# A change to a kernel

A Trainium2 kernel in raw Bass. Each change is traced through the code before it is run; then its result is given, and at the end why.

## The inputs

From the reference program:

~~~python
kernel_name = 'mk_seq_postln_d1_jaxref_r8_d99791'
_drawn_inputs = setup_inputs
def setup_inputs(seed: int=0):
    np.random.seed(seed)
    _w = jnp.asarray
    def _L0_attn_setup():
        import jax, jax.numpy as jnp
        import numpy as np
        D_MODEL = 128
        N_HEADS = 16
        HEAD_DIM = D_MODEL // N_HEADS
        SCALE = HEAD_DIM ** (-0.5)
        MIN_VAL = jnp.finfo(jnp.float32).min
        def _split_heads(y):
            B, T, _ = y.shape
            return y.reshape(B, T, N_HEADS, HEAD_DIM).transpose(0, 2, 1, 3)
        key = jax.random.key(seed)
        ks = jax.random.split(key, 7)
        B, T = (1, 256)
        s = D_MODEL ** (-0.5)
        return {'x': jax.random.normal(ks[0], (B, T, D_MODEL), dtype=jnp.float32), 'Wq': jax.random.normal(ks[1], (D_MODEL, D_MODEL), dtype=jnp.float32) * s, 'Wk1': jax.random.normal(ks[2], (D_MODEL, D_MODEL), dtype=jnp.float32) * s, 'Wk2': jax.random.normal(ks[3], (D_MODEL, D_MODEL), dtype=jnp.float32) * s, 'Wv': jax.random.normal(ks[4], (D_MODEL, D_MODEL), dtype=jnp.float32) * s, 'Wo': jax.random.normal(ks[5], (D_MODEL, D_MODEL), dtype=jnp.float32) * s, 'lambda_logit': jnp.zeros((N_HEADS,), dtype=jnp.float32)}
    _L0_attn_in = _L0_attn_setup()
    def _L0_ffn_setup():
        import jax, jax.numpy as jnp
        import numpy as np
        E = 8
        K = 2
        D = 128
        H = 4 * D
        EPS = 1e-05
        TEMP = 1.5
        key = jax.random.key(seed)
        ks = jax.random.split(key, 6)
        B, T = (2, 256)
        x = jax.random.normal(ks[0], (B, T, D), dtype=jnp.float32)
        gamma = jnp.ones((D,), dtype=jnp.float32)
        beta = jnp.zeros((D,), dtype=jnp.float32)
        router_w = jax.random.normal(ks[1], (E, D), dtype=jnp.float32) * 0.02
        W1 = jax.random.normal(ks[2], (E, D, H), dtype=jnp.float32) * 0.02
        W2 = jax.random.normal(ks[3], (E, H, D), dtype=jnp.float32) * 0.02
        return {'x': x, 'gamma': gamma, 'beta': beta, 'router_w': router_w, 'W1': W1, 'W2': W2}
    _L0_ffn_in = _L0_ffn_setup()
    _d = {'L0_attn_x': _L0_attn_in['x'], 'L0_attn_Wq': _L0_attn_in['Wq'], 'L0_attn_Wk1': _L0_attn_in['Wk1'], 'L0_attn_Wk2': _L0_attn_in['Wk2'], 'L0_attn_Wv': _L0_attn_in['Wv'], 'L0_attn_Wo': _L0_attn_in['Wo'], 'L0_attn_lambda_logit': _L0_attn_in['lambda_logit'], 'L0_ffn_gamma': _L0_ffn_in['gamma'], 'L0_ffn_beta': _L0_ffn_in['beta'], 'L0_ffn_router_w': _L0_ffn_in['router_w'], 'L0_ffn_W1': _L0_ffn_in['W1'], 'L0_ffn_W2': _L0_ffn_in['W2']}
    _x0 = _d['L0_attn_x']
    _d['L0_attn_x'] = jax.random.normal(jax.random.fold_in(jax.random.key(seed), 1), (8, 512, 128), dtype=_x0.dtype)
    del _x0
    return _d
def setup_inputs(seed=0):
    import zlib
    import numpy as np
    out = dict(_drawn_inputs(seed))
    spreads = {'L0_attn_lambda_logit': (0.0, 0.8), 'L0_ffn_gamma': (1.0, 0.6), 'L0_ffn_beta': (0.0, 0.8)}
    factors = {'L0_ffn_router_w': 8.0, 'L0_ffn_W1': 8.0, 'L0_ffn_W2': 8.0}
    for name, (base, spread) in spreads.items():
        noise = np.random.default_rng([zlib.crc32(name.encode()), seed]).standard_normal(out[name].shape)
        drawn = base * np.exp(spread * noise) if base else spread * noise
        out[name] = jnp.asarray(drawn.astype(out[name].dtype))
    for name, factor in factors.items():
        out[name] = (out[name] * factor).astype(out[name].dtype)
    return out
~~~

## The kernel

This version passes the check below. Parts that the changes do not touch are left out, as marked.

~~~python
import concourse.bass as bass
from concourse import mybir
from contextlib import ExitStack
FP32, BF16 = mybir.dt.float32, mybir.dt.bfloat16
ALU, ACT, AX = mybir.AluOpType, mybir.ActivationFunctionType, mybir.AxisListType
B, T, D = 8, 512, 128
NH, HD = 16, 8
P = 128
# ... lines 9 to 40 stand in the diff
    for name, slot in POST_SLOTS.items():
        put(slot, "post", name)
# ... lines 43 to 49 left out
    slot = FIRST_EXPERT_SLOT
    while tasks:
        for _ in range(min(EXPERT_TASKS[slot % len(EXPERT_TASKS)], len(tasks))):
# ... lines 53 to 56 left out
    for n, slot in enumerate(PREP_SLOTS):
# ... lines 58 to 63 left out
PSUM_TASKS = ("den_T", "out_proj", "xn_T", "logits", "hidden", "expert", "x_T", "proj", "values")
# ... lines 65 to 67 left out
STACK = 3 * len(WINDOWS) * HD
class Signal:
# ... lines 70 to 77 stand in the diff
        def sb(name, shape, dt=FP32):
            return ctx.enter_context(nc.sbuf_tensor(name, shape, dt))
        def pb(name, shape):
            return ctx.enter_context(nc.psum_tensor(name, shape, FP32))
        signals = []
        def signal(name, per_batch, step=1):
            signals.append(Signal(ctx.enter_context(nc.semaphore(name)), per_batch, step))
            return signals[-1]
        ident = sb("ident", [P, P])
        ident_bf = sb("ident_bf", [P, P], BF16)
        causal_bf = sb("causal_bf", [P, P], BF16)
# ... lines 89 to 93 left out
        lam_all = sb("lam_all", [P, NH])
        gamma_col, beta_col = sb("gamma_col", [P, 1]), sb("beta_col", [P, 1])
        wq_sb = sb("wq_sb", [P, 3, P])
        wv_sb, wo_sb = sb("wv_sb", [P, P]), sb("wo_sb", [P, P])
        rw_sb = sb("rw_sb", [P, E])
        w1_sb = sb("w1_sb", [P, E, F])
# ... lines 100 to 102 left out
        parts = sb("parts", [P, 3, 3, T], BF16)
        rest = sb("rest", [P, T])
        v_next = sb("v_next", [P, NT, D])
# ... lines 106 to 129 stand in the diff
        rstd = sb("rstd", [P, 3, NT])
        route_in = sb("route_in", [P, NT, E])
# ... lines 132 to 136 left out
        first = sb("first", [P, 2, NT])
# ... lines 138 to 142 left out
        acc = sb("acc", [P, NT, D])
        y_out = sb("y_out", [P, NT, D])
        scores = pb("scores", [P, 2, 2, 512])
        trans = pb("trans", [P, NT * P])
        heads = pb("heads", [P, T])
# ... lines 148 to 161 left out
        lo_made = signal("lo_made", 3)
        parts_out = signal("parts_out", sum(PARTS_STORED), 16)
# ... lines 164 to 181 stand in the diff
        inv_spread = signal("inv_spread", 1)
        denT_copied = signal("denT_copied", 1)
        attnT_done = signal("attnT_done", 1)
# ... lines 185 to 190 left out
        last_rstd = signal("last_rstd", 1)
        x1_done = signal("x1_done", 1)
        acc_set = signal("acc_set", 1)
# ... lines 194 to 196 left out
        router_exp = signal("router_exp", 1)
# ... lines 198 to 200 left out
        expert_done = signal("expert_done", E * NT)
        y_done = signal("y_done", 1)
        y_stored = signal("y_stored", 1, 16)
        def reader(task):
            name = task[1]
            return {
                "den_T": (denT_copied, 1), "out_proj": (r1_done, 1), "xn_T": (xnT_copied, 1),
                "logits": (logit_step, 2), "x_T": (xT_copied, 1), "values": (v_evacuated, 1),
                "proj": (rest_made, task[2] + 1) if name == "proj" else None,
                "hidden": (hidden_done, NF * task[2] + task[3] + 1) if name == "hidden" else None,
# ... lines 211 to 218 stand in the diff
        wide_bank = {}
        for batches in ({"late": B - 2, "post": B - 1}, {"late": B - 1}):
            for kind, t in order:
# ... lines 222 to 225 left out
        psum_count = {}
# ... lines 227 to 235 left out
        def run(engine, body):
            body(-1, ("prep",))
            body(0, ("attention", "prep"))
            body(1, ("attention", "prep", "post"))
            for b in range(2, B - 1):
                body(b, ("attention", "prep", "post", "late"))
# ... lines 242 to 259 stand in the diff
                    n = b + 1 if task[0] == "prep" else b - 1
                    yield task, n, task_bank(n, task)
# ... lines 262 to 265 left out
        def _(sp):
# ... lines 267 to 275 left out
            def body(b, stages):
# ... lines 277 to 283 left out
                if "prep" in stages:
                    if isinstance(b, int) and b == -1:
                        for dst, src in ((w1_sb[:, :, :], w1.rearrange("e d f -> d e f")),
                                         (w2_sb[:, :, :, :], w2.rearrange("e (n f) d -> f e n d", f=P))):
                            sp.dma_start(dst, src).then_inc(experts_in, 16)
                    for z in range(3):
                        sp.wait_ge(lo_made.sem, lo_made.after(n, z + 1))
                        for g in range(NG):
                            sp.wait_ge(stack_in[g].sem, stack_in[g].after(n - 1, 3 * len(WINDOWS)))
                        for slot, part in enumerate(STORED[:PARTS_STORED[z]]):
# ... lines 294 to 300 stand in the diff
                                sp.dma_start(stack[3 * HD * i:3 * HD * (i + 1), z, g * QUAD:(g + 1) * QUAD, :],
                                             scratch[z, g:NH:NG, slot:slot + 3, :, :].rearrange("h s d t -> (s d) h t"))\
                                  .then_inc(stack_in[g].sem, 16)
                if "late" in stages:
                    sp.wait_ge(y_done.sem, y_done.after(b - 2, 1))
                    sp.dma_start(rows(out, b - 2), y_out[:, :, :]).then_inc(y_stored.sem, 16)
# ... lines 307 to 310 left out
        def _(pool):
# ... lines 312 to 322 left out
            nc.gpsimd.affine_select(out=causal_bf[:, :], in_=causal_bf[:, :], compare_op=ALU.is_ge, fill=MASKED,
                                    base=0, pattern=[[-1, P]], channel_multiplier=1).then_inc(consts_made, 1)
# ... lines 325 to 346 stand in the diff
                            z = task[2]
                            pool.wait_ge(mid_made.sem, mid_made.after(n, z + 1))
                            nc.gpsimd.tensor_tensor(parts[:, z, 2, :], rest[:, :], parts[:, z, 1, :],
                                                    ALU.subtract).then_inc(lo_made.sem, 1)
# ... lines 351 to 363 left out
        @block.scalar
        def _(act):
# ... lines 366 to 391 stand in the diff
                        if name == "x_T":
                            act.wait_ge(psum_of(task).sem, psum_of(task).after(n, psum_count[task]))
                            act.wait_ge(prep_psum.sem, prep_psum.after(n - 1, len(PREP_TASKS)))
                            nc.scalar.activation(xT[:, :], bank[:, :], ACT.Copy).then_inc(xT_copied.sem, 1)
# ... lines 396 to 401 left out
                        if name == "values":
                            act.wait_ge(psum_of(task).sem, psum_of(task).after(n, psum_count[task]))
                            act.wait_ge(v_copied.sem, v_copied.after(n - 1, 1))
                            nc.scalar.activation(v_next[:, :, :], tiles(bank[:, :]), ACT.Copy)\
                                .then_inc(v_evacuated.sem, 1)
                        if name == "den_T":
                            act.wait_ge(psum_of(task).sem, psum_of(task).after(n, psum_count[task]))
# ... lines 409 to 416 stand in the diff
                            act.wait_ge(route_step.sem, route_step.after(n - 1, ROUTE_STEPS))
                            nc.scalar.activation(route_exp[:, :, :], route_in[:, :, :], ACT.Exp, scale=1.0 / TEMP)\
                                .then_inc(router_exp.sem, 1)
# ... lines 420 to 427 left out
        def _(dve):
# ... lines 429 to 450 left out
            def route(b, stages, slot, place):
# ... lines 452 to 482 left out
                if k == 14:
                    i = nc.vector.tensor_tensor(hit[:, 2, :, :], hit[:, 0, :, :], hit[:, 1, :, :], ALU.add)
                if k == 15:
                    i = nc.vector.scalar_tensor_tensor(out=gates[:, :, :], in0=hit[:, 2, :, :], scalar=0.5,
# ... lines 487 to 500 stand in the diff
                        if name == "proj":
                            z = task[2]
                            dve.wait_ge(psum_of(task).sem, psum_of(task).after(n, psum_count[task]))
                            dve.wait_ge(hi_made.sem, hi_made.after(n, z + 1))
                            dve.wait_ge(lo_made.sem, lo_made.after(n, z))
                            nc.vector.scalar_tensor_tensor(out=rest[:, :], in0=bank[:, :],
                                                           scalar=SCALE if z == 0 else 1.0, in1=parts[:, z, 0, :],
                                                           op0=ALU.mult, op1=ALU.subtract).then_inc(rest_made.sem, 1)
# ... lines 509 to 522 stand in the diff
                        if name == "out_proj":
                            dve.wait_ge(psum_of(task).sem, psum_of(task).after(n, psum_count[task]))
# ... lines 525 to 546 left out
                        if name == "hidden":
# ... lines 548 to 550 left out
                            m, used = (n, e - 2) if e >= 2 else (n - 1, e + E - 2)
                            used = ("post", "expert", used, NT - 1)
# ... lines 553 to 556 left out
                        if name == "expert":
                            e, t = task[2], task[3]
                            dve.wait_ge(psum_of(task).sem, psum_of(task).after(n, psum_count[task]))
# ... lines 560 to 565 stand in the diff
                                out=acc[:, t, :], in0=bank[:, 0:D], scalar=gates[:, t, e:e + 1],
                                in1=(acc if e else x1_twice)[:, t, :], op0=ALU.mult, op1=ALU.add).then_inc(expert_done.sem, 1)
                        if name == "norm3":
                            dve.wait_ge(expert_done.sem, expert_done.after(n, NT * E))
                            moments(n, 2, acc)
# ... lines 571 to 611 stand in the diff
                                v_next[:, :, :].rearrange("p t (h d) -> p t h d", d=HD)[:, :, g:NH:NG, :])
                        last.then_inc(v_copied.sem, 1)
            run(dve, body)
        @block.tensor
        def _(pe):
# ... lines 617 to 621 left out
            def side_task(task, n, bank, waits):
# ... lines 623 to 637 left out
                if name == "den_T":
                    pe.wait_ge(inv_spread.sem, inv_spread.after(n, 1))
                    for t in range(NT):
                        last = nc.tensor.transpose(bank[:, t * P:(t + 1) * P],
                                                   inv_wide[:, t, :, :].rearrange("p h d -> p (h d)"), ident[:, :])
                if name == "out_proj":
                    pe.wait_ge(attnT_done.sem, attnT_done.after(n, 1))
                    for t in range(NT):
                        last = nc.tensor.matmul(bank[:, t * P:(t + 1) * P], attnT[:, t * P:(t + 1) * P], wo_sb[:, :],
                                                start=True, stop=True)
                if name == "xn_T":
                    pe.wait_ge(xh_done.sem, xh_done.after(n, 1))
                    for t in range(NT):
                        last = nc.tensor.transpose(bank[:, t * P:(t + 1) * P], xh[:, t, :], ident[:, :])
# ... lines 652 to 665 stand in the diff
                    pe.wait_ge(hidden_done.sem, hidden_done.after(n, NF * (e + 1)))
                    for f in range(NF):
                        last = nc.tensor.matmul(bank[:, 0:D], hT[:, e % 2, f, t * P:(t + 1) * P],
                                                w2_sb[:, e, f, :], start=(f == 0), stop=(f == NF - 1))
                last.then_inc(psum_of(task).sem, 1)
            def bank_waits(b, stages):
                def batch(kind, b):
                    return b + {"prep": 1, "post": -1, "late": -2}[kind]
                last = {}
# ... lines 675 to 681 left out
                for kind, t in order:
# ... lines 683 to 685 left out
                    waits = []
                    for p, m in last.get(number, {}).values():
                        m = min(m, B - 1) if isinstance(m, int) else m
# ... lines 689 to 740 stand in the diff
    import numpy as np
# ... lines 742 to 752 left out
    for name, value in laid.items():
        arrays[f"{name}_dram"] = np.ascontiguousarray(value)
        args.append(nc.dram_tensor(f"{name}_dram", value.shape, FP32, kind="ExternalInput").ap())
    args.append(nc.dram_tensor("o_dram", (B, T, D), FP32, kind="ExternalOutput").ap())
# ... lines 757 to 759 left out
~~~

## The check

Each version is built for the chip and then run in the instruction-level simulator with its race detector on. The run must end, and the outputs must be finite and agree with the reference within bounds. A version can fail by a data race, a semaphore race, a deadlock, NaN or inf, wrong values, a read of memory that it has not written, or a refusal by the build. The simulator fills memory that was never written with NaN and refuses most reads of bytes that still belong to an earlier tile.

## Change 1, to the kernel above

~~~diff
--- before.py
+++ after.py
@@ -9,32 +9,67 @@
 NT = T // P
 E, F = 8, 512
 NF = F // P
+QUAD = 4
+NG = NH // QUAD
 UNITS = NH * NT
-QUAD = 4
-QUADS = UNITS // QUAD
-NG = NH // QUAD
-TILE_ORDER = (1, 0, 2, 3)
+WIDE = 512
 STRIP = P // QUAD
 SCALE = float(HD) ** -0.5
 EPS, TEMP, DENOM_MIN = 1e-5, 1.5, 1e-6
 MASKED = -1e30
 CREDIT = 32
 LAG_EXP = 1
-LAG_DIFF = QUAD + LAG_EXP
-LAG_TRANS = LAG_DIFF + 2
+LAG_DIFF = 3
+LAG_TRANS = 4
 LAG_COPY = LAG_TRANS + 1
-LAG_ABS = LAG_DIFF + 2
-LAG_DEN = LAG_ABS + 2
-LAG_PV = LAG_COPY + QUAD
+LAG_ABS = 4
+LAG_DEN = LAG_ABS + 1
+LAG_PV = LAG_COPY + 1
 LAG_SIDE = 1
+EXP_RING, DIFF_RING = 7, 12
+PAIR_CHUNKS = (((3, 0, 0),), ((2, 0, 0), (0, 0, 384)), ((1, 0, 0), (1, 1, 256)), ((3, 1, 0),), ((2, 1, 0), (0, 1, 384)))
+PLACE_OF_TILE = {3: 0, 2: 1, 0: 2, 1: 3}
+PAIRS = NH // 2
+KINDS = len(PAIR_CHUNKS)
+SLOTS = PAIRS * KINDS
+GROUP = SLOTS // NG
+SUM_SETS = {1: (0, 3, 1), 2: (3, 8, 4), 4: (4, 7, 1)}
+SUM_SET_OF = (0, 0, 1, 2, 2)
+PV_ORDER = (1, 3, 2, 0)
+V_SLOT = 9
+PV_STEPS = ((7, 0, ((1, 0), (1, 1))), (8, 0, ((3, 0), (3, 1))), (9, 0, ((3, 2), (3, 3), (2, 0))),
+            (9, 1, ((2, 1), (2, 2))), (9, 2, ((0, 0),)))
 SIDE = {}
-POST_SLOTS = {"spread": 8, "den_T": 9, "divide": 11, "out_proj": 13, "norm1": 15, "norm2": 18,
-              "xn_T": 19, "logits": 21, "router_exp": 22}
-FIRST_EXPERT_SLOT = 20
-EXPERT_TASKS = (1, 2, 1, 1, 1, 1, 1, 1, 0, 1, 1, 1, 1, 1, 1, 1)
-PREP_SLOTS = (24, 29, 36, 42, 43)
-def tile_of(q):
-    return TILE_ORDER[q % NT]
+POST_SLOTS = {'spread': 6, 'den_T': 7, 'divide': 8, 'out_proj': 10, 'norm1': 11, 'norm2': 13, 'xn_T': 14, 'logits': 15, 'router_exp': 16}
+FIRST_EXPERT_SLOT = 18
+EXPERT_TASKS = (2, 1, 2, 1, 2)
+PREP_SLOTS = (15, 18, 22, 26, 27)
+def units_of(c):
+    pair, kind = divmod(c, KINDS)
+    first = pair * 2 * NT
+    for t, second, col in PAIR_CHUNKS[kind]:
+        yield t, pair, second, col, first + NT * second + PLACE_OF_TILE[t]
+def head_of(pair, second):
+    return NG * (2 * (pair % 2) + second) + pair // 2
+def reductions(c):
+    kind = c % KINDS
+    units = list(units_of(c))
+    if kind == 2:
+        return [(0, 2, 256, units[0][4], NT)]
+    return [(i, 1, (u[0] + 1) * P, u[4], 1) for i, u in enumerate(units)]
+REDUCTIONS = [0]
+EXPS = [0]
+for _c in range(SLOTS):
+    REDUCTIONS.append(REDUCTIONS[-1] + len(reductions(_c)))
+    EXPS.append(EXPS[-1] + 2 * len(list(units_of(_c))))
+SETS = PAIRS * len(SUM_SETS)
+def exps_done(c, k):
+    return EXPS[c] + (EXPS[c + 1] - EXPS[c]) * (k + 1) // 2
+def maxima_done(c, k):
+    return 2 * REDUCTIONS[c] + (REDUCTIONS[c + 1] - REDUCTIONS[c]) * (k + 1)
+def pv_done_for(c):
+    last = {0: 3, 1: 0, 2: 1, 3: 3, 4: 0}[c % KINDS]
+    return c // GROUP * NT + PV_ORDER.index(last) + 1
 def _place():
     def put(slot, *task):
         SIDE.setdefault(slot, []).append(task)
@@ -70,8 +105,7 @@
     def __init__(self, sem, per_batch, step=1):
         self.sem, self.per, self.step = sem, per_batch, step
     def after(self, batch, n):
-        value = (batch * self.per + n) * self.step + CREDIT
-        return max(value, 1) if isinstance(value, int) else value
+        return max((batch * self.per + n) * self.step + CREDIT, 1)
 def build(nc, x, wqT, wk1T, wk2T, wvT, woT, lam, gamma, beta, rwT, w1, w2, out):
     ctx = ExitStack()
     with ctx:
@@ -106,24 +140,24 @@
         v_sb = sb("v_sb", [P, NT, NH, STRIP])
         scratch = nc.dram_tensor("parts_dram", [3, NH, len(STORED), HD, T], BF16).ap()
         stack = sb("stack", [STACK, 3, NH, T], BF16)
-        neg_max = sb("neg_max", [P, 2, QUAD, 2])
-        sums = sb("sums", [P, 4, 2, QUAD])
-        inv_l2 = sb("inv_l2", [P, 2, QUAD])
-        lam_l1 = sb("lam_l1", [P, 2, QUAD])
-        exps = sb("exps", [P, 2, 2, QUAD, T])
-        diff = exps[:, :, 1, :, :]
-        diffT = sb("diffT", [P, 2, QUAD, T])
-        abs_sum = sb("abs_sum", [P, 2, QUAD])
-        guard = sb("guard", [P, QUAD])
-        inv_den = sb("inv_den", [P, NT, NH])
-        inv_wide = sb("inv_wide", [P, NT, NH, HD])
+        neg_max = sb("neg_max", [P, 2, 2, 2])
+        sums = sb("sums", [P, 2, UNITS])
+        inv_l2 = sb("inv_l2", [P, UNITS])
+        lam_l1 = sb("lam_l1", [P, UNITS])
+        exps = sb("exps", [P, EXP_RING, 2, WIDE])
+        diff = exps[:, :, 1, :]
+        diffT = sb("diffT", [P, DIFF_RING, WIDE])
+        abs_sum = sb("abs_sum", [P, UNITS])
+        guard = sb("guard", [P, UNITS])
+        inv_den = sb("inv_den", [P, UNITS])
         denT = sb("denT", [P, T])
         x_res = sb("x_res", [P, NT, D])
         attnT = sb("attnT", [P, T])
         r1 = sb("r1", [P, NT, D])
+        inv_wide = r1[:, :, :].rearrange("p t (h d) -> p t h d", d=HD)
         x1 = sb("x1", [P, NT, D])
         xh = sb("xh", [P, NT, D])
-        xnT = sb("xnT", [P, T])
+        xnT = sb("xnT", [P, 2, T])
         stats = sb("stats", [P, 3, NT, 6])
         mv = sb("mv", [P, 3, NT, 2])
         var_eps = sb("var_eps", [P, 3, NT])
@@ -164,18 +198,18 @@
         stack_in = [signal(f"stack_in{g}", 3 * len(WINDOWS), 16) for g in range(NG)]
         v_evacuated = signal("v_evacuated", 1)
         v_copied = signal("v_copied", 1)
-        score_done = signal("score_done", 2 * UNITS)
-        max_done = signal("max_done", 2 * UNITS)
-        exp_done = signal("exp_done", 2 * UNITS)
-        inv_l2_done = signal("inv_l2_done", QUADS)
-        lam_l1_done = signal("lam_l1_done", QUADS)
+        score_done = signal("score_done", 2 * SLOTS)
+        max_done = signal("max_done", 2 * REDUCTIONS[SLOTS])
+        exp_done = signal("exp_done", EXPS[SLOTS])
+        inv_l2_done = signal("inv_l2_done", SETS)
+        lam_l1_done = signal("lam_l1_done", SETS)
         scaled_done = signal("scaled_done", UNITS)
-        diff_done = signal("diff_done", UNITS)
-        abs_done = signal("abs_done", 2 * QUADS)
-        trans_done = signal("trans_done", UNITS)
-        diffT_copied = signal("diffT_copied", UNITS)
-        pv_done = signal("pv_done", QUADS)
-        den_done = signal("den_done", 2 * QUADS)
+        diff_done = signal("diff_done", SLOTS)
+        abs_done = signal("abs_done", REDUCTIONS[SLOTS])
+        trans_done = signal("trans_done", SLOTS)
+        diffT_copied = signal("diffT_copied", SLOTS)
+        pv_done = signal("pv_done", NG * NT)
+        den_done = signal("den_done", 4)
         res_loaded = signal("res_loaded", 1, 16)
         post_psum = signal("post_psum", 4)
         expert_psum = signal("expert_psum", E * (NF + NT))
@@ -211,8 +245,8 @@
                 "expert": (expert_done, NT * task[2] + task[3] + 1) if name == "expert" else None,
             }[name]
         order = []
-        for slot in range(UNITS):
-            order += [("late", t) for t in SIDE.get(slot + UNITS, []) if t[1] in PSUM_TASKS]
+        for slot in range(SLOTS):
+            order += [("late", t) for t in SIDE.get(slot + SLOTS, []) if t[1] in PSUM_TASKS]
             order += [(t[0], t) for t in SIDE.get(slot, []) if t[1] in PSUM_TASKS]
         bank_of = {t: n % 2 for n, (_, t) in enumerate(order)}
         wide = side + [scores[:, i, k, :] for i in range(2) for k in range(2)]
@@ -242,18 +276,24 @@
             body(B - 1, ("attention", "post", "late"))
             body(B, ("trail", "post", "late"))
             body(B + 1, ("late",))
-        def units(b, stages, slot, lag):
-            u = slot - lag
-            if u >= 0:
-                return [(b, u)] if "attention" in stages else []
-            if "trail" in stages or ("attention" in stages and not (isinstance(b, int) and b == 0)):
-                return [(b - 1, u + UNITS)]
+        def chunks(b, stages, slot, lag):
+            c = slot - lag
+            if c >= 0:
+                return [(b, c)] if "attention" in stages else []
+            if "trail" in stages or ("attention" in stages and b):
+                return [(b - 1, c + SLOTS)]
             return []
+        def ring_e(n, c):
+            return (n * SLOTS + c) % EXP_RING
+        def ring_d(n, c):
+            return (n * SLOTS + c) % DIFF_RING
+        def earlier(n, c, by):
+            return divmod(n * SLOTS + c - by, SLOTS)
         def task_bank(n, task):
             return wide[bank_number(n, task)] if task in bank_of else None
         def side_tasks(b, stages, slot, lag=0):
             if "late" in stages:
-                for task in SIDE.get(slot - lag + UNITS, []):
+                for task in SIDE.get(slot - lag + SLOTS, []):
                     yield task, b - 2, task_bank(b - 2, task)
             for task in SIDE.get(slot - lag, []):
                 if task[0] in stages:
@@ -294,7 +334,7 @@
                             sp.dma_start(scratch[z, :, slot, :, :], parts[:, z, part, :]).then_inc(parts_out.sem, 16)
                     sp.wait_ge(parts_out.sem, parts_out.after(n, sum(PARTS_STORED)))
                     for g in range(NG):
-                        sp.wait_ge(score_done.sem, score_done.after(n - 1, 2 * (g + 1) * QUAD * NT))
+                        sp.wait_ge(score_done.sem, score_done.after(n - 1, 2 * (g + 1) * GROUP))
                         for z in range(3):
                             for i, window in enumerate(WINDOWS):
                                 slot = window if z else 0
@@ -325,22 +365,31 @@
             pool.wait_ge(consts_made, CONSTS - 1)
             nc.gpsimd.tensor_copy(ident_bf[:, :], ident[:, :]).then_inc(consts_made, 1)
             def body(b, stages):
-                for slot in range(UNITS):
-                    for n, u in units(b, stages, slot, LAG_DIFF):
-                        q, j = divmod(u, QUAD)
-                        w = (tile_of(q) + 1) * P
-                        if j == 0:
-                            pool.wait_ge(exp_done.sem, exp_done.after(n, 2 * (u + QUAD)))
-                            nc.gpsimd.tensor_tensor(lam_l1[:, q % 2, :], sums[:, q % 4, 0, :], lam_all[:, q // NT:NH:NG],
-                                                    ALU.mult).then_inc(lam_l1_done.sem, 1)
-                            pool.wait_ge(lam_l1_done.sem, lam_l1_done.after(n, q + 1))
-                            pool.wait_ge(inv_l2_done.sem, inv_l2_done.after(n, q + 1))
-                        nc.gpsimd.tensor_scalar(diff[:, q % 2, j, 0:w], exps[:, q % 2, 1, j, 0:w],
-                                                inv_l2[:, q % 2, j:j + 1], lam_l1[:, q % 2, j:j + 1],
-                                                ALU.mult, ALU.mult).then_inc(scaled_done.sem, 1)
-                        pool.wait_ge(scaled_done.sem, scaled_done.after(n, u + 1))
-                        nc.gpsimd.tensor_tensor(diff[:, q % 2, j, 0:w], diff[:, q % 2, j, 0:w],
-                                                exps[:, q % 2, 0, j, 0:w], ALU.subtract).then_inc(diff_done.sem, 1)
+                for slot in range(SLOTS):
+                    for n, c in chunks(b, stages, slot, LAG_DIFF):
+                        pair, kind = divmod(c, KINDS)
+                        ring = ring_e(n, c)
+                        count = pair * len(SUM_SETS) + SUM_SET_OF[kind] + 1
+                        if kind in (0, 2, 3):
+                            last = [k for k in SUM_SETS if SUM_SET_OF[k] == SUM_SET_OF[kind]][0]
+                            lo, hi, step = SUM_SETS[last]
+                            mine = slice(pair * 2 * NT + lo, pair * 2 * NT + hi, step)
+                            pool.wait_ge(exp_done.sem, exp_done.after(n, EXPS[pair * KINDS + last + 1]))
+                            wide = (hi - lo + step - 1) // step
+                            lam = lam_all[:, head_of(pair, 0):head_of(pair, 1) + 1:NG] if kind == 2 else \
+                                lam_all[:, head_of(pair, kind // 3):head_of(pair, kind // 3) + 1].broadcast_to([P, wide])
+                            nc.gpsimd.tensor_tensor(lam_l1[:, mine], sums[:, 0, mine], lam, ALU.mult)\
+                                .then_inc(lam_l1_done.sem, 1)
+                        pool.wait_ge(lam_l1_done.sem, lam_l1_done.after(n, count))
+                        pool.wait_ge(inv_l2_done.sem, inv_l2_done.after(n, count))
+                        for t, _, _, col, i in units_of(c):
+                            w = (t + 1) * P
+                            nc.gpsimd.tensor_scalar(diff[:, ring, col:col + w], exps[:, ring, 1, col:col + w],
+                                                    inv_l2[:, i:i + 1], lam_l1[:, i:i + 1],
+                                                    ALU.mult, ALU.mult).then_inc(scaled_done.sem, 1)
+                        pool.wait_ge(scaled_done.sem, scaled_done.after(n, EXPS[c + 1] // 2))
+                        nc.gpsimd.tensor_tensor(diff[:, ring, :], diff[:, ring, :], exps[:, ring, 0, :], ALU.subtract)\
+                            .then_inc(diff_done.sem, 1)
                     for task, n, bank in side_tasks(b, stages, slot, 2 * LAG_SIDE):
                         name = task[1]
                         if name == "proj":
@@ -366,26 +415,27 @@
             act.wait_ge(lam_spread, 1)
             nc.scalar.activation(lam_all[:, :], side[0][:, 0:NH], ACT.Exp, scale=-1.0).then_inc(lam_exp, 1)
             def body(b, stages):
-                for slot in range(UNITS):
+                for slot in range(SLOTS):
                     for k in range(2):
-                        for n, u in units(b, stages, slot, LAG_EXP):
-                            q, j = divmod(u, QUAD)
-                            w = (tile_of(q) + 1) * P
+                        for n, c in chunks(b, stages, slot, LAG_EXP):
+                            ring = ring_e(n, c)
+                            m, used = earlier(n, c, EXP_RING)
                             if k == 0:
-                                act.wait_ge(diff_done.sem, diff_done.after(n, u + 1 - 2 * QUAD))
+                                act.wait_ge(diff_done.sem, diff_done.after(m, used + 1))
                             else:
-                                act.wait_ge(trans_done.sem, trans_done.after(n, u + 1 - 2 * QUAD))
-                                act.wait_ge(abs_done.sem, abs_done.after(n, 2 * (q - 2) + j // 2 + 1))
-                            act.wait_ge(max_done.sem, max_done.after(n, 2 * u + k + 1))
-                            nc.scalar.activation(exps[:, q % 2, k, j, 0:w], scores[:, u % 2, k, 0:w],
-                                                 ACT.Exp, bias=neg_max[:, q % 2, j, k:k + 1],
-                                                 accum_out=sums[:, q % 4, k, j:j + 1]).then_inc(exp_done.sem, 1)
-                        for n, u in units(b, stages, slot, LAG_COPY) if k == 0 else ():
-                            q, j = divmod(u, QUAD)
-                            w = (tile_of(q) + 1) * P
-                            act.wait_ge(trans_done.sem, trans_done.after(n, u + 1))
-                            act.wait_ge(pv_done.sem, pv_done.after(n, q - 1))
-                            nc.scalar.activation(diffT[:, q % 2, j, 0:w], trans[:, 0:w], ACT.Copy)\
+                                act.wait_ge(trans_done.sem, trans_done.after(m, used + 1))
+                                act.wait_ge(abs_done.sem, abs_done.after(m, REDUCTIONS[used + 1]))
+                            act.wait_ge(max_done.sem, max_done.after(n, maxima_done(c, k)))
+                            for i, (t, _, _, col, place) in enumerate(units_of(c)):
+                                w = (t + 1) * P
+                                nc.scalar.activation(exps[:, ring, k, col:col + w], scores[:, c % 2, k, col:col + w],
+                                                     ACT.Exp, bias=neg_max[:, c % 2, k, i:i + 1],
+                                                     accum_out=sums[:, k, place:place + 1]).then_inc(exp_done.sem, 1)
+                        for n, c in chunks(b, stages, slot, LAG_COPY) if k == 0 else ():
+                            m, used = earlier(n, c, DIFF_RING)
+                            act.wait_ge(trans_done.sem, trans_done.after(n, c + 1))
+                            act.wait_ge(pv_done.sem, pv_done.after(m, pv_done_for(used)))
+                            nc.scalar.activation(diffT[:, ring_d(n, c), :], trans[:, :], ACT.Copy)\
                                 .then_inc(diffT_copied.sem, 1)
                     for task, n, bank in side_tasks(b, stages, slot):
                         name = task[1]
@@ -409,8 +459,8 @@
                             nc.scalar.activation(denT[:, :], bank[:, :], ACT.Copy).then_inc(denT_copied.sem, 1)
                         if name == "xn_T":
                             act.wait_ge(psum_of(task).sem, psum_of(task).after(n, psum_count[task]))
-                            act.wait_ge(expert_psum.sem, expert_psum.after(n - 1, psum_count[("post", "hidden", E - 1, NF - 1)]))
-                            nc.scalar.activation(xnT[:, :], bank[:, :], ACT.Identity, bias=beta_col[:, 0:1],
+                            act.wait_ge(expert_psum.sem, expert_psum.after(n - 2, psum_count[("post", "hidden", E - 1, NF - 1)]))
+                            nc.scalar.activation(xnT[:, n % 2, :], bank[:, :], ACT.Identity, bias=beta_col[:, 0:1],
                                                  scale=gamma_col[:, 0:1]).then_inc(xnT_copied.sem, 1)
                         if name == "router_exp":
                             act.wait_ge(logit_step.sem, logit_step.after(n, 2))
@@ -487,14 +537,15 @@
                                                        in1=probs[:, :, :], op0=ALU.mult, op1=ALU.mult)
                 i.then_inc(route_step.sem, 1)
             def body(b, stages):
-                for slot in range(UNITS):
+                for slot in range(SLOTS):
                     route(b, stages, slot, 0)
-                    for n, u in units(b, stages, slot, LAG_DEN):
-                        q, j = divmod(u, QUAD)
-                        if j == QUAD - 1:
-                            dve.wait_ge(abs_done.sem, abs_done.after(n, 2 * (q + 1)))
-                            nc.vector.scalar_tensor_tensor(out=guard[:, :], in0=sums[:, q % 4, 0, :], scalar=DENOM_MIN,
-                                                           in1=abs_sum[:, q % 2, :], op0=ALU.mult, op1=ALU.max)\
+                    for n, c in chunks(b, stages, slot, LAG_DEN):
+                        if (c + 1) % (SLOTS // 2) == 0:
+                            i = (c + 1) // (SLOTS // 2)
+                            half = slice((i - 1) * UNITS // 2, i * UNITS // 2)
+                            dve.wait_ge(abs_done.sem, abs_done.after(n, REDUCTIONS[c + 1]))
+                            nc.vector.scalar_tensor_tensor(out=guard[:, half], in0=sums[:, 0, half], scalar=DENOM_MIN,
+                                                           in1=abs_sum[:, half], op0=ALU.mult, op1=ALU.max)\
                                 .then_inc(den_done.sem, 1)
                     for task, n, bank in side_tasks(b, stages, slot, LAG_SIDE):
                         name = task[1]
@@ -509,14 +560,17 @@
                             dve.wait_ge(rest_made.sem, rest_made.after(n, z + 1))
                             nc.vector.tensor_copy(parts[:, z, 1, :], rest[:, :]).then_inc(mid_made.sem, 1)
                         if name == "spread":
-                            dve.wait_ge(den_done.sem, den_done.after(n, 2 * QUADS))
+                            dve.wait_ge(den_done.sem, den_done.after(n, 4))
                             dve.wait_ge(post_psum.sem, post_psum.after(n - 1, psum_count[("post", "den_T")]))
-                            nc.vector.tensor_copy(inv_wide[:, :, :, :],
-                                                  inv_den[:, :, :].unsqueeze(3).broadcast_to([P, NT, NH, HD]))\
-                                .then_inc(inv_spread.sem, 1)
+                            by_head = inv_den[:, :].rearrange("p (g k s) -> p k g s", g=NG, s=NT)
+                            for t in range(NT):
+                                last = nc.vector.tensor_copy(
+                                    inv_wide[:, t, :, :].rearrange("p (k g) d -> p k g d", g=NG),
+                                    by_head[:, :, :, PLACE_OF_TILE[t]].unsqueeze(3).broadcast_to([P, QUAD, NG, HD]))
+                            last.then_inc(inv_spread.sem, 1)
                         if name == "divide":
                             dve.wait_ge(denT_copied.sem, denT_copied.after(n, 1))
-                            dve.wait_ge(pv_done.sem, pv_done.after(n, QUADS))
+                            dve.wait_ge(pv_done.sem, pv_done.after(n, NG * NT))
                             nc.vector.scalar_tensor_tensor(out=attnT[:, :], in0=heads[:, :], scalar=-1.0,
                                                            in1=denT[:, :], op0=ALU.mult, op1=ALU.mult)\
                                 .then_inc(attnT_done.sem, 1)
@@ -560,6 +614,7 @@
                             if e == 0:
                                 dve.wait_ge(route_step.sem, route_step.after(n, ROUTE_STEPS))
                                 dve.wait_ge(acc_set.sem, acc_set.after(n, 1))
+                                dve.wait_ge(y_done.sem, y_done.after(n - 1, 1))
                             else:
                                 dve.wait_ge(expert_done.sem, expert_done.after(n, NT * (e - 1) + t + 1))
                             nc.vector.scalar_tensor_tensor(
@@ -571,41 +626,44 @@
                         if name == "finish":
                             dve.wait_ge(y_stored.sem, y_stored.after(n - 1, 1))
                             normalise(n, 2, y_out, acc).then_inc(y_done.sem, 1)
-                    for n, u in units(b, stages, slot, LAG_DIFF):
-                        q, j = divmod(u, QUAD)
-                        if j:
-                            continue
-                        dve.wait_ge(exp_done.sem, exp_done.after(n, 2 * (u + QUAD)))
-                        dve.wait_ge(diff_done.sem, diff_done.after(n, u - QUAD))
-                        nc.vector.reciprocal(inv_l2[:, q % 2, :], sums[:, q % 4, 1, :]).then_inc(inv_l2_done.sem, 1)
+                    for n, c in chunks(b, stages, slot, LAG_EXP + 1):
+                        pair, kind = divmod(c, KINDS)
+                        if kind in SUM_SETS:
+                            lo, hi, step = SUM_SETS[kind]
+                            mine = slice(pair * 2 * NT + lo, pair * 2 * NT + hi, step)
+                            dve.wait_ge(exp_done.sem, exp_done.after(n, EXPS[c + 1]))
+                            nc.vector.reciprocal(inv_l2[:, mine], sums[:, 1, mine]).then_inc(inv_l2_done.sem, 1)
                     route(b, stages, slot, 1)
-                    for n, u in units(b, stages, slot, 0):
-                        q, j = divmod(u, QUAD)
-                        w = (tile_of(q) + 1) * P
-                        dve.wait_ge(exp_done.sem, exp_done.after(n, 2 * (u + 1 - 2 * QUAD)))
+                    for n, c in chunks(b, stages, slot, 0):
+                        m, used = earlier(n, c, 2)
+                        dve.wait_ge(exp_done.sem, exp_done.after(m, EXPS[used + 1]))
                         for k in range(2):
-                            dve.wait_ge(score_done.sem, score_done.after(n, 2 * u + k + 1))
-                            nc.vector.tensor_reduce(neg_max[:, q % 2, j, k:k + 1], scores[:, u % 2, k, 0:w], AX.X,
-                                                    ALU.max, negate=True).then_inc(max_done.sem, 1)
+                            dve.wait_ge(score_done.sem, score_done.after(n, 2 * c + k + 1))
+                            for i, many, w, _, _ in reductions(c):
+                                col = PAIR_CHUNKS[c % KINDS][i][2]
+                                nc.vector.tensor_reduce(
+                                    neg_max[:, c % 2, k, i:i + many],
+                                    scores[:, c % 2, k, col:col + many * w].rearrange("p (i w) -> p i w", w=w),
+                                    AX.X, ALU.max, negate=True).then_inc(max_done.sem, 1)
                     route(b, stages, slot, 2)
                     route(b, stages, slot, 3)
-                    for n, u in units(b, stages, slot, LAG_ABS):
-                        q, j = divmod(u, QUAD)
-                        if j % 2 == 0:
-                            continue
-                        w = (tile_of(q) + 1) * P
-                        dve.wait_ge(diff_done.sem, diff_done.after(n, u + 1))
-                        nc.vector.tensor_reduce(abs_sum[:, q % 2, j - 1:j + 1], diff[:, q % 2, j - 1:j + 1, 0:w], AX.X,
-                                                ALU.add, apply_absolute_value=True).then_inc(abs_done.sem, 1)
-                    for n, u in units(b, stages, slot, LAG_DEN):
-                        q, j = divmod(u, QUAD)
-                        if j == QUAD - 1:
-                            dve.wait_ge(den_done.sem, den_done.after(n, 2 * q + 1))
-                            nc.vector.reciprocal(inv_den[:, tile_of(q), q // NT:NH:NG], guard[:, :])\
-                                .then_inc(den_done.sem, 1)
-                    if slot == LAG_PV and "attention" in stages:
+                    for n, c in chunks(b, stages, slot, LAG_ABS):
+                        dve.wait_ge(diff_done.sem, diff_done.after(n, c + 1))
+                        for i, many, w, place, step in reductions(c):
+                            col = PAIR_CHUNKS[c % KINDS][i][2]
+                            nc.vector.tensor_reduce(
+                                abs_sum[:, place:place + (many - 1) * step + 1:step],
+                                diff[:, ring_e(n, c), col:col + many * w].rearrange("p (i w) -> p i w", w=w),
+                                AX.X, ALU.add, apply_absolute_value=True).then_inc(abs_done.sem, 1)
+                    for n, c in chunks(b, stages, slot, LAG_DEN):
+                        if (c + 1) % (SLOTS // 2) == 0:
+                            i = (c + 1) // (SLOTS // 2)
+                            half = slice((i - 1) * UNITS // 2, i * UNITS // 2)
+                            dve.wait_ge(den_done.sem, den_done.after(n, 2 * i - 1))
+                            nc.vector.reciprocal(inv_den[:, half], guard[:, half]).then_inc(den_done.sem, 1)
+                    if slot == V_SLOT and "attention" in stages:
                         dve.wait_ge(v_evacuated.sem, v_evacuated.after(b, 1))
-                        dve.wait_ge(pv_done.sem, pv_done.after(b - 1, QUADS))
+                        dve.wait_ge(pv_done.sem, pv_done.after(b - 1, NG * NT))
                         for g in range(NG):
                             last = nc.vector.tensor_copy(
                                 v_sb[:, :, g:NH:NG, g * HD:(g + 1) * HD],
@@ -652,14 +710,14 @@
                 if name == "logits":
                     pe.wait_ge(xnT_copied.sem, xnT_copied.after(n, 1))
                     for t in range(NT):
-                        last = nc.tensor.matmul(bank[:, t * E:(t + 1) * E], xnT[:, t * P:(t + 1) * P], rw_sb[:, :],
+                        last = nc.tensor.matmul(bank[:, t * E:(t + 1) * E], xnT[:, n % 2, t * P:(t + 1) * P], rw_sb[:, :],
                                                 start=True, stop=True)
                 if name == "hidden":
                     e, f = task[2], task[3]
                     if isinstance(n, int) and n == 0 and e == f == 0:
                         pe.wait_ge(experts_in, 2 * 16)
                     pe.wait_ge(xnT_copied.sem, xnT_copied.after(n, 1))
-                    last = nc.tensor.matmul(bank[:, :], w1_sb[:, e, f * P:(f + 1) * P], xnT[:, :],
+                    last = nc.tensor.matmul(bank[:, :], w1_sb[:, e, f * P:(f + 1) * P], xnT[:, n % 2, :],
                                             start=True, stop=True)
                 if name == "expert":
                     e, t = task[2], task[3]
@@ -689,52 +747,58 @@
                         if not (isinstance(m, int) and m < 0):
                             waits.append((*reader(p)[:1], m, reader(p)[1]))
                     if number not in last:
-                        waits.append((exp_done, B - 1, 2 * UNITS))
+                        waits.append((exp_done, B - 1, EXPS[SLOTS]))
                     found[t] = waits
                     last[number] = {kind: (t, batch(kind, b))}
                 return found
             def body(b, stages):
                 waits = bank_waits(b, stages)
-                for slot in range(UNITS):
-                    for n, u in units(b, stages, slot, 0):
-                        q, j = divmod(u, QUAD)
-                        g, t = q // NT, tile_of(q)
-                        w = (t + 1) * P
-                        if q % NT == 0 and j == 0:
+                for slot in range(SLOTS):
+                    for n, c in chunks(b, stages, slot, 0):
+                        g = c // GROUP
+                        if c % GROUP == 0:
                             pe.wait_ge(stack_in[g].sem, stack_in[g].after(n, 3 * len(WINDOWS)))
+                        m, used = earlier(n, c, 2)
                         for k in range(2):
-                            pe.wait_ge(exp_done.sem, exp_done.after(n, 2 * (u - 2) + k + 1))
-                            nc.tensor.matmul(scores[:, u % 2, k, 0:w], stack[:, 0, QUAD * g + j, t * P:(t + 1) * P],
-                                             stack[:, 1 + k, QUAD * g + j, 0:w], start=True, stop=False)
-                            nc.tensor.matmul(scores[:, u % 2, k, w - P:w], ident_bf[:, :], causal_bf[:, :],
-                                             start=False, stop=True).then_inc(score_done.sem, 1)
+                            pe.wait_ge(exp_done.sem, exp_done.after(m, exps_done(used, k)))
+                            for t, pair, second, col, _ in units_of(c):
+                                w = (t + 1) * P
+                                h = QUAD * g + 2 * (pair % 2) + second
+                                nc.tensor.matmul(scores[:, c % 2, k, col:col + w], stack[:, 0, h, t * P:(t + 1) * P],
+                                                 stack[:, 1 + k, h, 0:w], start=True, stop=False)
+                                last = nc.tensor.matmul(scores[:, c % 2, k, col + w - P:col + w], ident_bf[:, :],
+                                                        causal_bf[:, :], start=False, stop=True)
+                            last.then_inc(score_done.sem, 1)
                     for task, n, bank in side_tasks(b, stages, slot):
                         if task in bank_of:
                             side_task(task, n, bank, waits[task])
-                    for n, u in units(b, stages, slot, LAG_PV):
-                        q, j = divmod(u, QUAD)
-                        g, t = q // NT, tile_of(q)
-                        i = j - (QUAD - 1 - t)
-                        if i < 0:
-                            continue
-                        if q == 0:
-                            pe.wait_ge(v_copied.sem, v_copied.after(n, 1))
-                            pe.wait_ge(attnT_done.sem, attnT_done.after(n - 1, 1))
-                        pe.wait_ge(diffT_copied.sem, diffT_copied.after(n, QUAD * (q + 1)))
-                        for k in range(QUAD):
-                            last = nc.tensor.matmul(
-                                heads[k * STRIP:(k + 1) * STRIP, t * P:(t + 1) * P], v_sb[:, i, NG * k + g, :],
-                                diffT[:, q % 2, k, i * P:(i + 1) * P],
-                                start=(q == 0 and i == 0), stop=(g == NG - 1 and i == t), skip_group_check=True)
-                        if i == t:
-                            last.then_inc(pv_done.sem, 1)
-                    for n, u in units(b, stages, slot, LAG_TRANS):
-                        q, j = divmod(u, QUAD)
-                        pe.wait_ge(diff_done.sem, diff_done.after(n, u + 1))
-                        pe.wait_ge(diffT_copied.sem, diffT_copied.after(n, u))
-                        for i in range(tile_of(q) + 1):
+                    for place, late, pieces in PV_STEPS:
+                        for n, c in chunks(b, stages, slot, LAG_PV + late):
+                            if c % GROUP != place:
+                                continue
+                            g = c // GROUP
+                            if c == PV_STEPS[0][0]:
+                                pe.wait_ge(v_copied.sem, v_copied.after(n, 1))
+                                pe.wait_ge(attnT_done.sem, attnT_done.after(n - 1, 1))
+                            pe.wait_ge(diffT_copied.sem, diffT_copied.after(n, c + 1))
+                            for t, i in pieces:
+                                for k in range(QUAD):
+                                    kind = {3: (0, 3), 2: (1, 4), 0: (1, 4), 1: (2, 2)}[t][k % 2]
+                                    source = (2 * g + k // 2) * KINDS + kind
+                                    col = next(x[3] for x in units_of(source) if x[0] == t and x[2] == k % 2) + i * P
+                                    last = nc.tensor.matmul(
+                                        heads[k * STRIP:(k + 1) * STRIP, t * P:(t + 1) * P], v_sb[:, i, NG * k + g, :],
+                                        diffT[:, ring_d(n, source), col:col + P],
+                                        start=(c == PV_STEPS[0][0] and i == 0), stop=(g == NG - 1 and i == t), skip_group_check=True)
+                                if i == t:
+                                    last.then_inc(pv_done.sem, 1)
+                    for n, c in chunks(b, stages, slot, LAG_TRANS):
+                        m, used = earlier(n, c, 1)
+                        pe.wait_ge(diff_done.sem, diff_done.after(n, c + 1))
+                        pe.wait_ge(diffT_copied.sem, diffT_copied.after(m, used + 1))
+                        for i in range(NT):
                             last = nc.tensor.transpose(trans[:, i * P:(i + 1) * P],
-                                                       diff[:, q % 2, j, i * P:(i + 1) * P], ident[:, :])
+                                                       diff[:, ring_e(n, c), i * P:(i + 1) * P], ident[:, :])
                         last.then_inc(trans_done.sem, 1)
             run(pe, body)
 def kernel(**inputs):
~~~

### Trace

1. Hunks in order.
- Constants: SLOTS = 8·5 = 40, GROUP = 10, EXP_RING 7, DIFF_RING 12, lags EXP 1, DIFF 3, TRANS 4, ABS 4, COPY 5, DEN 5, PV 6; new slot tables, PV_STEPS, V_SLOT 9.
- Signal.after: integers only.
- Buffers: exps, diffT become rings; sums, inv_l2, lam_l1, abs_sum, guard, inv_den hold all 64 units; inv_wide aliases r1; xnT doubled.
- Signals: new per-batch counts.
- order, chunks, side_tasks: SLOTS for UNITS.
- sp: score_done wait 2(g+1)·GROUP.
- pool, act, dve, pe: attention loops rewritten per chunk; spread rewritten; y_done wait added; xnT by n % 2.

2. Counts. Units per kind are 1,2,2,1,2 = 8 a pair, so EXPS[40] = 128; prefix 0,2,6,10,12,16. scaled_done gains one per unit, and EXPS[c+1]//2 matches (c=0: 1, c=1: 3, c=39: 64). Reductions per kind are 1,2,1,1,2. lam_l1 fires at kinds 0,2,3 and inv_l2 at kinds 1,2,4: three a pair, SETS = 24. pv_done fires at (1,1), (3,3), (2,2), (0,0), the PV_ORDER, 16 a batch. All agree with the declarations.

3. Layout. Every chunk fills 512 columns (512; 384+128; 256+256), so the full-width subtract, four transposes and copy read written bytes. Places: t=3→0, t=2→1, t=0→2, t=1→3, +4 for second. Set (0,3,1) is kinds 0,1; (3,8,4) = 3,7 is kind 2; (4,7,1) is kinds 3,4. In kind 1 the second `start=True` in the scores bank follows the first unit's finished mask matmul, so clearing bits costs nothing. Head: stack index 4g+2(pair%2)+second holds head NG·k+g = head_of. In spread, place = 16g+4k+s matches `(g k s)`, and h = 4k+g matches `(k g)`. Kind 2 lam slice for pair 0 is 0:5:4, two heads.

4. Deadlock around the sum sets? Pool at slot 3 (c=0) waits exps of chunk 1 (act slot 2) and inv_l2 count 1 (dve slot 3, c=1). Pool at c=3 (slot 6) needs chunk 4's inv_l2, dve slot 6. In dve slot 6 that precedes the max and abs parts; abs there waits diff of chunk 2, pool slot 5. pe slot 7 transposes chunk 3, behind pool slot 6. Act slot s waits trans of chunk s−8 and s−5, issued on pe at slots s−4 and s−1. No cycle.

5. PV. Place 7 runs at slot 10g+13, place 8 at +14, place 9 at +15, +16, +17. Sources for t=1: 10g+2, 10g+7 ≤ c=7. t=3: up to 10g+8. t=2, t=0: up to 10g+9. `diffT_copied.after(n, c + 1)` covers each. `start` holds only for c=7, t=1, i=0, once per quadrant; later tiles overwrite on clear bits. Ring reuse: the copy of c waits pv_done_for(c−12). c=12 (act slot 17) needs count 2 (t=3 done, pe slot 15). c=13 needs 4 (pe slot 17), act slot 18. c=16, 21 need 4. pe slot 17 reaches PV before any wait on act slot 17's later work except side tasks. Closed.

6. v_sb and heads. g=3 runs at the next body's slots 3 to 7. V_SLOT 9 waits all 16; the first PV at slot 13 waits v_copied and attnT_done (divide, dve slot 9). den second half is at c=39, dve slot 4 of the next body, before spread at 7.

7. exps ring. k=0 waits diff_done of c−7; k=1 waits trans_done and abs_done of c−7. These are all readers. neg_max and scores wait on exp_done of c−2.

8. sums reuse across batches, with the old `diff_done.after(n, u - QUAD)` wait removed. Guard second half of batch n−1 reads sums[:, 0, 32:64] at dve slot 4; the overwrite begins at c=20, behind max_done at dve slot 20, a later completed DVE instruction. Guard first half at slot 24 precedes the next batch's maxima. inv_l2[0:3] rewrite waits exp of chunk (n,1), which waited diff_done of (n−1,34): pool's reads at chunks 0,1 are covered. For pair 7: exp of (n,36) waited diff (n,29), later than (n−1,39). lam_l1 and abs_sum rewrites follow the same chains; guard is read by a reciprocal whose den_done spread waits on.

9. inv_wide as r1. Spread of batch n writes r1 after `den_done.after(n, 4)`; earlier readers of r1 include norm1 of batch n−1 on DVE, a whole body earlier, and its lines are left out. PE reads inv_wide in den_T(n). out_proj's DVE write of r1 waits psum of out_proj, which waits attnT_done, which waits denT_copied, which waits den_T's psum. That closes the read-then-overwrite. If pool reads r1 it does so in omitted lines.

10. Expert schedule. 64 tasks from slot 18, counts by slot%5 = 2,1,2,1,2, eight per five slots: 40 slots, 18 to 57, so the tail runs as late slots 0 to 17. Batch n's experts start at post slot 18 after batch n−1's end at late slot 17, and order puts late first. With LAG_SIDE, dve ends n−1's last expert at slot 18; the first expert task of n comes after at least four hidden tasks, slot 20 or later. norm3 and finish placement is left out. The first acc write now waits `y_done.after(n - 1, 1)`; a deadlock needs finish placed after it on DVE. norm3 and finish come as late tasks, late tasks yielded first; their placement in lines 53–56 decides and is not printed.

11. xnT. xn_T(n) at slot 14 now writes one of two halves; the wait on n−2 covers the same half. gates: router_exp at 16 waits `route_step.after(n - 1, ROUTE_STEPS)`; the gates write at step 15 comes after slot 16. Expert tasks of n−1 read gates until dve slot 18. Route steps take four places per slot at most, so 16 steps starting at slot 16 reach k=15 no sooner than slot 19; the slot mapping and waits are left out. x1_twice(n) is written near norm1, read only at e=0 of n−1, long before. hT waits use e−2 across batches.

12. stack reload. sp waits 20(g+1) scores of n−1; g=3 needs all 80. pe at c=0 of the next body waits stack_in[0] only. CREDIT covers negative batches: earlier(0,0,7) = (−1,33), diff value −40+34+32 = 26 ≤ 32; exp: −128+EXPS[39]=124 → 28; pv: c=28 gives −16+12+32 = 28.

13. Space and legality. exps 7·2·512·4 = 28 KiB against 32; diffT 24 against 16; xnT +2; inv_wide −2; small buffers about +1.5. Net growth near 5.5 KiB; the total cannot be formed. Broadcast operand on GpSimd is SBUF only; spread patterns have three free dims. Semaphore totals are no larger than before.

14. Weighing. No printed line gives a certain fault. The riskiest new access is the r1 alias, closed by the attnT_done chain for PE; the remaining risk lies in same-engine reuse on DVE (gates, r1) and finish placement, all in omitted lines. The forecast is a pass.

Verdict before the run: it passes the check (chance of passing: 62 in 100).

### Result

The version passed the check.

## Why change 1 passed

A near version failed with a data race:

~~~text
RaceCondition: Single-core race (core 0)
WRITE(acc) without proper synchronization with prior op READ(acc) which is DVE instruction #701, but this WRITE is only synchronized with DVE instructions through #695.
Prior Instruction I-9032 : DVE TensorScalarPtr wait:S[last_rstd]>=33 out=[dt.float32@y_out_set:[[512, 128], [1, 128]]] in=[dt.float32@acc_set:[[512, 128], [1, 128]], dt.float32@mv_set+16:[[24, 128], [1, 1]], dt.float32@rstd_set+8:[[12, 128], [1, 1]]] op0=AluOpType.subtract reverse0=False op1=AluOpType.mult reverse1=False apply_transpose=False is_tensor_scalar_addr=False is_scalar_tensor_tensor=False is_tensor_tensor_scan=False negate_second_output=False 
[cut]
~~~

From that version to this one:

~~~diff
--- before.py
+++ after.py
@@ -615,4 +615,5 @@
                                 dve.wait_ge(route_step.sem, route_step.after(n, ROUTE_STEPS))
                                 dve.wait_ge(acc_set.sem, acc_set.after(n, 1))
+                                dve.wait_ge(y_done.sem, y_done.after(n - 1, 1))
                             else:
                                 dve.wait_ge(expert_done.sem, expert_done.after(n, NT * (e - 1) + t + 1))
~~~

The weakest place is the reuse of `acc` between batches. The `e == 0` expert step of batch n overwrites `acc[:, t, :]` from `x1_twice`, while `finish` of batch n−1 reads `acc` in `normalise(n, 2, y_out, acc).then_inc(y_done.sem, 1)`. Expert tasks fill slots 18 to 57, so the tail of batch n−1 and the first expert step of batch n fall close together on VectorE.

The change adds `dve.wait_ge(y_done.sem, y_done.after(n - 1, 1))`, which holds the write until that read has completed. Without it the near version raced. I-9032 writes `y_out`, reads `acc`, and waits `last_rstd>=33` (CREDIT 32 + 1), so it is `finish` of batch 0. The writer is cut from the message; the one line that differs stands directly before the `e == 0` write, so the repair points to that step of batch 1. The message has the write synchronised only through #695 while the read is #701.

The message shows that program order is not enough for a write after a read on VectorE; a wait or an explicit drain is needed between them. The Trainium skill, "VectorE: DVE Perf Modes", measures stale data for a same-engine read after a write; it does not say this for a write after a read, and the chip case is not run. The earlier kernel lacked this wait, and the placement of `finish` there lies in lines left out.

The trace in hindsight. Step 10 met the deciding wait but tested it only for deadlock, not as the guard on `acc`; step 14 ranked the `r1` alias riskiest instead. Steps 2 to 8 recount correctly.

False in step 12: "c=28 gives −16+12+32 = 28"; `pv_done_for(28)` is 10, so 26, still within CREDIT. False in step 13: "Semaphore totals are no larger than before"; `inv_l2_done` and `lam_l1_done` rise from 16 to 24 and `abs_done` from 32 to 56. Also "about +1.5": the small buffers grow by 1264 bytes, so the net growth is about 5.2 KiB, not "near 5.5 KiB".

Steps 9, 10 and 11 rested on left-out lines; step 11's route timing was a guess. The pass settles, for the simulator, `finish` placement, `gates`, `r1` and space.

To carry over. When a change moves a schedule so that one batch's tail meets the next batch's start, list each buffer the new batch overwrites first and find the wait on the old batch's last reader, also when both are on VectorE. Ask of each added wait what access it orders, not only whether it can deadlock.
